# A change to a kernel

A Trainium2 kernel in raw Bass. Each change is traced through the code before it is run; then its result is given, and at the end why.

## The inputs

From the reference program:

~~~python
kernel_name = 'mk_adaln_d2_jaxref_r8_555c92'
~~~

The reference program's inputs, by name, type and shape:

~~~text
L0_attn_x: float32 [2, 1024, 128]
L0_attn_wqkv: float32 [128, 3072]
L0_attn_wo: float32 [1024, 128]
L0_ffn_w1s: float32 [128, 512]
L0_ffn_w2s: float32 [128, 512]
L0_ffn_w3s: float32 [512, 128]
L0_ffn_W1: float32 [8, 128, 512]
L0_ffn_W2: float32 [8, 128, 512]
L0_ffn_W3: float32 [8, 512, 128]
L0_ffn_Wg: float32 [128, 8]
L0_c: float32 [2, 128]
L0_wmod: float32 [128, 768]
L1_attn_wq: float32 [128, 128]
L1_attn_aq: float32 [16, 128]
L1_attn_bq: float32 [128, 16]
L1_attn_wk: float32 [128, 128]
L1_attn_ak: float32 [16, 128]
L1_attn_bk: float32 [128, 16]
L1_attn_wv: float32 [128, 128]
L1_attn_av: float32 [16, 128]
L1_attn_bv: float32 [128, 16]
L1_attn_wo: float32 [128, 128]
L1_attn_ao: float32 [16, 128]
L1_attn_bo: float32 [128, 16]
L1_ffn_gate_w: float32 [8, 128]
L1_ffn_w1: float32 [8, 128, 512]
L1_ffn_w2: float32 [8, 512, 128]
L1_c: float32 [2, 128]
L1_wmod: float32 [128, 768]
~~~

## The kernel

This version passes the check below. Parts that the changes do not touch are left out, as marked.

~~~python
from contextlib import ExitStack
import numpy as np
import concourse.bass as bass
from concourse import mybir
ALU = mybir.AluOpType
ACT = mybir.ActivationFunctionType
F32 = mybir.dt.float32
F16 = mybir.dt.float16
BF16 = mybir.dt.bfloat16
AX_X = mybir.AxisListType.X
P = 128
LAYERS = 2
B, S, D = 2, 1024, 128
TPB = S // P
NT = B * TPB
# ... lines 16 to 24 left out
RING = 4
BANK = 512
# ... lines 27 to 170 left out
def norm(block, buffers, c, layer, shift, scale, zeros=None, x_ready=None, ident_ready=None, mod_ready=None):
# ... lines 172 to 176 left out
    halves = [slice(b * TPB, (b + 1) * TPB) for b in range(B)]
# ... lines 178 to 188 left out
    def _(dve):
# ... lines 190 to 203 left out
        for i, half in enumerate(halves):
# ... lines 205 to 207 left out
            for q in range(2 * i, 2 * i + 2):
                part = slice(q * per_bank, (q + 1) * per_bank)
# ... lines 210 to 232 left out
def project_rope(core, c, b, wqkv, rope, Qp, Kp, V):
# ... lines 234 to 236 left out
    RING = QK
    LAG = 2
    with core.scope() as s:
# ... lines 240 to 280 left out
        def _(dve):
# ... lines 282 to 287 left out
            def rotate(t, a, first=False):
                for ch in range(QK):
# ... lines 290 to 299 left out
                    elif not first:
# ... lines 301 to 356 left out
def attend(core, c, U, Qp, Kp, V, ctxT, q_orders, k_heads):
    HW = P // U
    LOOPS = H // U // 2
    TILES = 2 * TPB
    tiles = [(a, i) for a in range(2) for i in ORDER]
    items = [(p, h) for p in range(TILES) for h in range(U)]
    N = len(items)
# ... lines 364 to 371 left out
    with core.scope() as s:
# ... lines 373 to 392 left out
        def steps(n, it, item_tasks, tile_tasks):
            for lag, task in item_tasks:
                m = n - lag
                if 0 <= m < N:
                    task(it, m)
                elif m < 0 and it is not FIRST:
                    task(it - 1, m + N)
            for lag, task in tile_tasks:
                m, turn = n - lag + 1, it
                if m < U:
                    if it is FIRST:
                        continue
                    m, turn = m + N, it - 1
# ... lines 406 to 408 left out
        def turns(eng, item_tasks, tile_tasks):
            for n in range(N):
                steps(n, FIRST, item_tasks, tile_tasks)
            with eng.Fori(1, LOOPS, 1) as it:
                for n in range(N):
                    steps(n, it, item_tasks, tile_tasks)
            for n in range(N, N + NORMALISE + 1):
# ... lines 416 to 433 left out
        def _(pe):
            def scores(it, n):
                p, h = items[n]
                a, i = tiles[p]
                if n % (N // 2) == 0:
                    pe.wait_ge(staged[a], (it + 1) * (16 * DMAS))
                pe.wait_ge(exped, it * N + n + 1)
# ... lines 441 to 449 left out
            def turn(it, n):
                p, h = items[n]
                pe.wait_ge(exped, it * N + n + 1 + 2)
# ... lines 453 to 484 left out
        def _(dve):
# ... lines 486 to 488 left out
            def row_max(it, n):
                p, h = items[n]
                dve.wait_ge(scored, it * N + n + 1)
                dve.tensor_reduce(negmax[:, n % 4:n % 4 + 1], score[n % 2][:, 0:width[p]], AX_X, ALU.max,
                                  negate=True).then_inc(maxed, 1)
            def invert(it, p):
                dve.wait_ge(exped, it * N + (p + 1) * U + 2)
# ... lines 496 to 508 left out
        def _(act):
# ... lines 510 to 513 left out
            def exponentials(it, n):
                p, h = items[n]
                act.wait_ge(maxed, it * N + n + 1)
# ... lines 517 to 582 left out
        before = s.sbuf("before", [P, P], F32)
# ... lines 584 to 692 left out
def finish_tokens(dve, c, r, step, sent, q, shared):
    part = slice(4 * q, 4 * q + 4)
# ... lines 695 to 832 left out
def shared_expert(core, c, w, first, acc, meanwhile, finish=None):
    CHUNKS = NT * P // BANK // 2
    TPC = BANK // P
    with core.scope() as s:
# ... lines 837 to 841 left out
        upped, gelued, multiplied, y_ready, taken = (
            s.sem(n) for n in ("upped", "gelued", "multiplied", "y_ready", "taken"))
# ... lines 844 to 878 left out
        def _(dve):
# ... lines 880 to 885 left out
            if finish is not None:
                for q in range(first):
                    finish(dve, taken, sent, q, acc[:, q * TPC:(q + 1) * TPC, :])
            for ch in range(CHUNKS):
                dve.wait_ge(y_ready, ch + 1)
                if finish is not None:
                    finish(dve, taken, sent, first + ch, y_ps[ch][:])
# ... lines 893 to 895 left out
ROWS = 64
SHIFT_ROW = 32
class Narrow:
    def __init__(self, s):
        self.QT = s.sbuf("QT", [P, B * H // 2, S], F16)
        self.KT = s.sbuf("KT", [P, B * H // 2, S], F16)
# ... lines 902 to 906 left out
def norm_and_weights(core, c, ins, w):
    RANK = 16
    with core.scope() as s:
# ... lines 910 to 922 left out
        def _(pool):
# ... lines 924 to 926 left out
            pool.memset(w.big[SHIFT_ROW:ROWS], BIG).then_inc(cleared, 1)
            pool.wait_ge(cleared, 3)
            pool.memset(w.big[ROWS + SHIFT_ROW:P], BIG).then_inc(cleared, 1)
            pool.wait_ge(cleared, 4)
        @block.scalar
        def _(act):
            act.wait_ge(cleared, 1)
            for part in range(2):
                for pair in range(4):
                    rows = c.identh[:].rearrange("r (a q d p) -> r a q d p", a=2, q=2, p=4)[:, :, 0, :, pair]\
                                      .unsqueeze(2).broadcast_to([P, 2, 2, HD1])
                    to = w.spread[:, 0, part, pair].rearrange("r (a s i d) -> r a s i d", a=2, i=2, d=HD1)
                    act.copy(to[:, :, 0:2, part, :], rows)
                    to = w.spread[:, 1, part, pair].rearrange("r (a i s d) -> r a i s d", a=2, s=2, d=HD1)
                    act.copy(to[:, :, part, :, :], rows)
        norm(block, buffers, c, 1, SA, CA)
        @block.sync
        def _(sp):
            for buffer, name in ((a_qkv, "a_qkv"), (b_qkv, "b_qkv"), (b_o, "b_o"), (w_qkv, "w_qkv")):
                sp.dma_start(buffer[:], ins["lora_" + name]).then_inc(loaded, 16)
            sp.dma_start(a_o[:].rearrange("k (g r d) -> k g r d", g=4, r=4),
                         ins["lora_a_o"].rearrange("k g (r z) -> k g r z", r=4)[:, :, :, 0:HD1]).then_inc(loaded, 16)
            padded = ins["lora_w_o"].rearrange("(r z) g d -> g r z d", r=4)
            for g in range(4):
                sp.dma_start(w_o[32 * g:32 * g + 32, :], padded[g, :, 0:HD1, :]).then_inc(loaded, 16)
        @block.tensor
        def _(pe):
            pe.wait_ge(loaded, 16 * LOADS)
            for j in range(3):
                pe.matmul(low_qkv[:, j, :], a_qkv[:, j, :], b_qkv[:, j, :], start=True, stop=True)
            pe.matmul(low_o[:], a_o[:], b_o[:], start=True, stop=True).then_inc(product, 1)
        @block.vector
        def _(dve):
            dve.wait_ge(loaded, 16 * LOADS)
            dve.wait_ge(product, 1)
            dve.scalar_tensor_tensor(out=w_qkv[:, 0:2], in0=low_qkv[:, 0:2], scalar=1.0 / RANK, in1=w_qkv[:, 0:2],
                                     op0=ALU.mult, op1=ALU.add)
            dve.scalar_tensor_tensor(out=w.wv[:], in0=low_qkv[:, 2], scalar=1.0 / RANK, in1=w_qkv[:, 2],
                                     op0=ALU.mult, op1=ALU.add)
            dve.scalar_tensor_tensor(out=w_o[:], in0=low_o[:], scalar=1.0 / RANK, in1=w_o[:],
                                     op0=ALU.mult, op1=ALU.add).then_inc(summed, 1)
            dve.wait_ge(summed, 1)
            for which, scale in ((0, float(HD1) ** -0.5), (1, 1.0)):
                for q in range(2):
                    dve.tensor_scalar(w.wqk[:, which].rearrange("k (a q d p) -> k q p a d", a=2, q=2, p=4)[:, q],
                                      w_qkv[:, which].rearrange("k (q p a d) -> k q p a d", a=2, q=2, p=4)[:, q],
                                      scale, None, ALU.mult)
            for b in range(B):
                dve.tensor_tensor(w.wo[:, b, :], w_o[:], c.gate_a[:, b, :], ALU.mult)
def attend_narrow(core, c, w):
    GROUPS = B * 4
    HALF = 4
    E_STEPS = [(0, j) for j in range(4)] + [(1, j) for j in range(8)]
    M_STEPS = [("diagonal", 0), (3, 0), (2, 0), (1, 0), ("diagonal", 1), (7, 1), (6, 1), (5, 1),
               (4, 0), (5, 0), (6, 0), (7, 0)]
    STEPS = len(E_STEPS)
    N = GROUPS * STEPS
    OFF = STEPS + 4
    PV_LAG, TURN, NORM, CTX, OUT = 2, STEPS, 4, 6, 8
    TOTAL = N + OFF + OUT + 1
    RINGS = 3
    SLOT_PARTS = ((0, 1, 0, 1), (0, 0, 1, 1))
    ROW_DMAS = 2 * 2 * 4
    WARM = 4
    SHIFT_DMAS = 2
    def last_of_half(e):
        return 0 <= e < N and e % STEPS in (3, STEPS - 1)
    def halves_before(e):
        return 2 * (e // STEPS) + (e % STEPS > 3)
    def columns(e):
        half, j = E_STEPS[e % STEPS]
        first = max(j - HALF * half, 0) * P
        return half, j, first, BANK - first
    def diagonal(e):
        half, j = E_STEPS[e % STEPS]
        return j >= HALF * half
    def diagonals_until(e):
        return sum(diagonal(k) for k in range(e + 1))
    taken_by, jobs_so_far = {}, WARM
    for u in range(TOTAL):
        e = u - OFF
        jobs_so_far += u < N
        for name, n, here in (("normed", halves_before(e - NORM), last_of_half(e - NORM)),
                              ("turned", halves_before(e - CTX), last_of_half(e - CTX) and (e - CTX) // STEPS % 4 == 3),
                              ("output", halves_before(e - OUT), last_of_half(e - OUT) and (e - OUT) // STEPS % 4 == 3)):
            if here:
                jobs_so_far += 1
                taken_by[name, n] = jobs_so_far
        jobs_so_far += u < N
# ... lines 1016 to 1021 stand in the diff
        PT = [s.sbuf(f"PT{i}", [P, 4, BANK], F32) for i in range(RINGS)]
        parts = [s.sbuf(f"parts{i}", [P, 2, 2, TPB, 3], F32) for i in range(2)]
        low = s.sbuf("low", [P, 2, 2 * TPB], F32)
        low_parts = [s.sbuf(f"low_parts{i}", [P, 2, 2, 2 * TPB], F16) for i in range(2)]
        shift = [s.sbuf(f"shift{i}", [8 * TPB, P], F16) for i in range(2)]
        ctx = [s.sbuf(f"ctx{i}", [P, BANK], F32) for i in range(2)]
        inv = [s.sbuf(f"inv{i}", [P, HALF, 4], F32) for i in range(2)]
        ctxn = s.sbuf("ctxn", [P, NT, D], F32)
        ctxT = s.sbuf("ctxT", [P, BANK], F32)
        mx = [s.psum(f"mx{i}", [P, 2, BANK]) for i in range(2)]
        st = [s.psum(f"st{i}", [P, BANK]) for i in range(RINGS)]
        pv = s.psum("pv", [P, BANK])
        (projected, hi_done, lo_done, moved, cleared, bordered, filled, taken, maxed, lowest, low_hi, low_lo,
         shifted, scored, exped, selected, pv_done, ctx_read, inverted) = (
            s.sem(n) for n in ("projected", "hi_done", "lo_done", "moved", "cleared", "bordered", "filled",
                               "taken", "maxed", "lowest", "low_hi", "low_lo", "shifted", "scored", "exped",
                               "selected", "pv_done", "ctx_read", "inverted"))
        rows_in = [[s.sem(f"rows_in{b}{q}") for q in range(2)] for b in range(B)]
        block = s.block()
        PROJ = [(b, half, which) for b in range(B) for half in range(2) for which in (1, 0)]
        MOVES = [(1, half, pair) for half in range(2) for pair in range(2)] + \
                [(which, half, pair) for pair in (2, 3) for half in range(2) for which in (1, 0)]
        JOBS = [("project", n) for n in range(4)] + [("move", n) for n in range(len(MOVES))] + \
               [("values", n) for n in range(4)] + [("project", n) for n in range(4, 8)]
        FIRST_JOBS = 8
        def moves_until(n):
            return sum(kind != "project" for kind, _ in JOBS[:n + 1])
        def wait_bank(eng, n):
            kind, k = JOBS[n - RINGS]
            eng.wait_ge(lo_done, k + 1) if kind == "project" else eng.wait_ge(moved, moves_until(n - RINGS))
        def load_rows(sp, b, q):
            tokens = slice(b * S, (b + 1) * S)
            for which, T in ((1, w.KT), (0, w.QT)):
                for a in range(2):
                    for slot, part in enumerate(SLOT_PARTS[which]):
                        row, r = ROWS * a + HD1 * slot, ROWS * a + 32 * q
                        pair = b * (H // 2) + 4 * q
                        sp.dma_start(T[row:row + HD1, pair:pair + 4, :], split[r:r + 32, part, which, tokens])\
                          .then_inc(rows_in[b][q], 16)
        def load_shift(sp, G):
            sp.wait_ge(taken, taken_by["lowest", G])
            for a in range(2):
                row = ROWS * a + SHIFT_ROW
                sp.dma_start(w.QT[row:row + 2, 2 * G:2 * G + 2, :],
                             shift[G % 2][4 * TPB * a:4 * TPB * (a + 1), :]).then_inc(shifted, 16)
        @block.sync
        def _(sp):
            sp.wait_ge(lo_done, 4)
            load_rows(sp, 0, 1)
            load_shift(sp, 0)
            sp.wait_ge(lo_done, 8)
            load_rows(sp, 1, 0)
            load_shift(sp, 1)
            load_rows(sp, 1, 1)
            for G in range(2, GROUPS):
                load_shift(sp, G)
        @block.gpsimd
        def _(pool):
            pool.memset(V[:], 0.0).then_inc(cleared, 1)
            pool.wait_ge(cleared, 1)
            pool.memset(V[:, :, :, HD1:HD1 + 1], 1.0).then_inc(cleared, 1)
            pool.wait_ge(cleared, 2)
            n = 0
            for T, value in ((w.QT, 0.0), (w.KT, float(np.array([BIG, BIG], np.float16).view(np.float32)[0]))):
                for a in range(2):
                    rows = slice(ROWS * a + SHIFT_ROW, ROWS * (a + 1))
                    pool.memset(T[rows, 4:].rearrange("p q k -> p (q k)").bitcast(F32), value).then_inc(bordered, 1)
                    n += 1
                    pool.wait_ge(bordered, n)
            for e in range(N):
                if diagonal(e):
                    pool.wait_ge(exped, 4 * (e + 1))
                    block_ = PT[e % RINGS][:, :, 0:P]
                    pool.affine_select(out=block_, in_=block_, compare_op=ALU.is_ge, fill=0.0, base=0,
                                       pattern=[[0, 4], [1, P]], channel_multiplier=-1).then_inc(selected, 1)
        @block.tensor
        def _(pe):
            def job(n):
                kind, k = JOBS[n]
                if n >= RINGS:
# ... lines 1102 to 1107 left out
                elif kind == "move":
# ... lines 1109 to 1125 left out
            def slot():
                nonlocal jobs
                if jobs >= 2:
                    pe.wait_ge(taken, jobs - 1)
                jobs += 1
                return mx[(jobs - 1) % 2]
# ... lines 1132 to 1138 left out
            def maxima(u, p):
                G, (kind, part) = u // STEPS, M_STEPS[u % STEPS]
                b, g = divmod(G, 4)
                out = slot()
                if p == 0 and G == 0 and u in (0, 4):
                    pe.wait_ge(moved, 2 if u == 0 else 4)
                    pe.wait_ge(taken, 2 if u == 0 else 4)
                if p == 0 and G == 1 and u % STEPS == 0:
                    pe.wait_ge(moved, len(MOVES))
                if p == 0 and G >= 2 and u % (2 * STEPS) == 0:
                    pe.wait_ge(rows_in[b][g // 2], 16 * ROW_DMAS)
                    pe.wait_ge(bordered, 4)
                if kind == "diagonal":
                    for a in range(2):
                        pe.matmul(out[:, a, :].rearrange("p (t k) -> p t k", t=HALF), c.identb[:],
                                  c.causal[:].unsqueeze(1).broadcast_to([P, HALF, P]), start=True, stop=False)
                    for k in range(HALF):
                        t = (part * HALF + k) * P
                        for a in range(2):
                            rows = slice(ROWS * a, ROWS * (a + 1))
                            last = pe.matmul(out[:, a, k * P:(k + 1) * P], w.QT[rows, 2 * G + p, t:t + P],
                                             w.KT[rows, 2 * G + p, t:t + P], start=False, stop=(k == HALF - 1))
                else:
                    k0, k1 = part * BANK, min(kind * P, (part + 1) * BANK)
                    for a in range(2):
                        rows = slice(ROWS * a, ROWS * (a + 1))
                        t = kind * P
                        last = pe.matmul(out[:, a, 0:k1 - k0], w.QT[rows, 2 * G + p, t:t + P],
                                         w.KT[rows, 2 * G + p, k0:k1], start=True, stop=True)
                last.then_inc(filled, 1)
            def scores(e, heads):
                G = e // STEPS
                half, j, first, width = columns(e)
                if e % STEPS == 0 and heads[0] == 0:
                    pe.wait_ge(shifted, 16 * SHIFT_DMAS * (G + 1))
                n = 4 * e + heads[-1]
                if n >= RINGS:
                    pe.wait_ge(exped, n - RINGS + 1)
                else:
                    pe.wait_ge(lo_done, len(PROJ))
                q0 = half * BANK + first
                k0 = j * P
                for h in heads:
                    rows = slice(ROWS * (h % 2), ROWS * (h % 2 + 1))
                    pair = 2 * G + h // 2
                    pe.matmul(st[(4 * e + h) % RINGS][:, 0:width], w.KT[rows, pair, k0:k0 + P],
                              w.QT[rows, pair, q0:q0 + width], start=True, stop=True).then_inc(scored, 1)
            def turn_lowest(G):
                out = slot()
                pe.wait_ge(low_lo, G + 1)
                pe.matmul(out[0:8 * TPB, 0, 0:P], low_parts[G % 2][:].rearrange("p a s t -> p (a s t)"), c.identh[:],
                          start=True, stop=True).then_inc(filled, 1)
            def turn_context(n):
                out = slot()
                pe.wait_ge(ctx_read, n + 1)
                for k in range(HALF):
                    last = pe.transpose(out[:, 0, k * P:(k + 1) * P], ctx[n % 2][:, k * P:(k + 1) * P], c.identf[:])
                last.then_inc(filled, 1)
            def turn_normed(n):
                out = slot()
                b, half = n // 8, n % 2
                pe.wait_ge(taken, taken_by["normed", n])
                for k in range(HALF):
                    last = pe.transpose(out[:, 0, k * P:(k + 1) * P], ctxn[:, b * TPB + half * HALF + k, :], c.identf[:])
                last.then_inc(filled, 1)
            def output(n):
                out = slot()
                b, half = n // 8, n % 2
                pe.wait_ge(taken, taken_by["turned", n])
                for k in range(HALF):
                    last = pe.matmul(out[:, 0, k * P:(k + 1) * P], ctxT[:, k * P:(k + 1) * P], w.wo[:, b, :],
                                     start=True, stop=True)
                last.then_inc(filled, 1)
            def products(e):
                b, g = divmod(e // STEPS, 4)
                half, j, first, width = columns(e)
                pe.wait_ge(exped, 4 * (e + 1))
                if diagonal(e):
                    pe.wait_ge(selected, diagonals_until(e))
                if j == 0 and halves_before(e) > 0:
                    pe.wait_ge(ctx_read, halves_before(e))
                for r in range(4):
# ... lines 1221 to 1226 stand in the diff
                    job(FIRST_JOBS + u)
                if 0 <= e < N:
# ... lines 1229 to 1234 stand in the diff
                    turn_context(halves_before(e - NORM))
                if last_of_half(e - CTX) and (e - CTX) // STEPS % 4 == 3:
                    turn_normed(halves_before(e - CTX))
                if last_of_half(e - OUT) and (e - OUT) // STEPS % 4 == 3:
                    output(halves_before(e - OUT))
                if 0 <= e - PV_LAG < N:
                    products(e - PV_LAG)
                if 0 <= e < N:
# ... lines 1243 to 1248 stand in the diff
        def _(act):
            for n, (kind, k) in enumerate(JOBS):
                act.wait_ge(projected, n + 1)
                src = st[n % RINGS]
                if kind == "project":
                    b, half, which = PROJ[k]
                    t0 = b * S + half * BANK
                    act.copy(split[:, 0, which, t0:t0 + BANK], src[:]).then_inc(hi_done, 1)
                elif kind == "move":
                    which, half, pair = MOVES[k]
                    to = (w.QT, w.KT)[which][:, pair, half * BANK:(half + 1) * BANK]
                    if which == 1:
                        act.activation(to, src[:], ACT.Identity, bias=w.big[:]).then_inc(moved, 1)
                    else:
                        act.copy(to, src[:]).then_inc(moved, 1)
                else:
                    act.copy(V[:, 4 * k:4 * k + 4, :, 0:HD1],
                             src[:].rearrange("p (t h d) -> p t h d", t=4, h=H)).then_inc(moved, 1)
            for e in range(N + PV_LAG):
                if e < N:
                    half, j, first, width = columns(e)
                    if e >= RINGS:
                        act.wait_ge(pv_done, e - RINGS + 1)
                    for r in range(4):
                        n = 4 * e + r
                        act.wait_ge(scored, n + 1)
                        act.activation(PT[e % RINGS][:, r, 0:width], st[n % RINGS][:, 0:width], ACT.Exp)\
                           .then_inc(exped, 1)
                if last_of_half(e - PV_LAG):
                    n = halves_before(e - PV_LAG)
                    act.wait_ge(pv_done, e - PV_LAG + 1)
                    if n >= 2:
                        act.wait_ge(taken, taken_by["normed", n - 2])
                    act.copy(ctx[n % 2][:], pv[:]).then_inc(ctx_read, 1)
        @block.vector
        def _(dve):
            for i in range(2):
                dve.memset(parts[i][:], 3e38).then_inc(maxed, 1)
            def low_part(k):
                b, half, which = PROJ[k]
                n = JOBS.index(("project", k))
                dve.wait_ge(hi_done, k + 1)
                t0 = b * S + half * BANK
                dve.tensor_tensor(split[:, 1, which, t0:t0 + BANK], st[n % RINGS][:],
                                  split[:, 0, which, t0:t0 + BANK], ALU.subtract).then_inc(lo_done, 1)
            for k in range(4):
                low_part(k)
            jobs = 0
            def slot():
                nonlocal jobs
                dve.wait_ge(filled, jobs + 1)
                jobs += 1
                return mx[(jobs - 1) % 2]
            for n in range(WARM):
                half, pair = divmod(n, 2)
                dve.tensor_copy(w.QT[:, pair, half * BANK:(half + 1) * BANK], slot()[:, 0, :]).then_inc(taken, 1)
            def maxima(u, p):
                G, (kind, part) = u // STEPS, M_STEPS[u % STEPS]
                if u == 0 and p == 0:
                    dve.wait_ge(maxed, 2)
                if u % STEPS == 0 and p == 0 and G >= 2:
                    dve.wait_ge(lowest, G - 1)
                heads = parts[G % 2][:, :, p]
                src = slot()
                if kind == "diagonal":
                    dve.tensor_reduce(heads[:, :, HALF * part:HALF * (part + 1), 0],
                                      src[:].rearrange("p a (t k) -> p a t k", t=HALF), AX_X, ALU.max,
                                      negate=True).then_inc(taken, 1)
                else:
                    width = min(kind * P - part * BANK, BANK)
                    dve.tensor_reduce(heads[:, :, kind, 1 + part], src[:, :, 0:width], AX_X, ALU.max,
                                      negate=True).then_inc(taken, 1)
            def combine(G):
                dve.wait_ge(taken, jobs)
                if G >= 1:
                    dve.wait_ge(low_lo, G)
                if G >= 2:
                    dve.wait_ge(filled, taken_by["lowest", G - 2])
                dve.tensor_reduce(low[:], parts[G % 2][:].rearrange("p a q t k -> p a (q t) k"), AX_X, ALU.min)\
                   .then_inc(lowest, 1)
# ... lines 1329 to 1334 left out
            def take_shift(G):
# ... lines 1336 to 1338 left out
                dve.tensor_copy(shift[G % 2][:], src[0:8 * TPB, 0, 0:P]).then_inc(taken, 1)
            def normalise(n):
                b, g, half = n // 8, n // 2 % 4, n % 2
                src = slot()[:, 0, :].rearrange("p (t r d) -> p t r d", t=HALF, r=4)
                if n >= 2:
                    dve.wait_ge(taken, taken_by["normed", n - 2])
# ... lines 1345 to 1347 left out
                dve.tensor_tensor(ctxn[:, t0:t0 + HALF, 32 * g:32 * g + 32].rearrange("p t (r d) -> p t r d", r=4),
                                  src[:, :, :, 0:HD1], inv[n % 2][:].unsqueeze(3).broadcast_to([P, HALF, 4, HD1]),
                                  ALU.mult).then_inc(taken, 1)
            def take_turned(n):
                src = slot()
                dve.tensor_copy(ctxT[:], src[:, 0, :]).then_inc(taken, 1)
            def add_output(n):
# ... lines 1355 to 1358 left out
                dve.tensor_tensor(xs, src[:, 0, :], xs, ALU.add).then_inc(taken, 1)
            for u in range(TOTAL):
                e = u - OFF
                if u < N:
# ... lines 1363 to 1369 left out
                if u < N:
                    maxima(u, 1)
                if u >= TURN and (u - TURN) % STEPS == 0 and u - TURN < N:
                    take_shift((u - TURN) // STEPS)
                if u < N and u % STEPS == STEPS - 1:
# ... lines 1375 to 1377 left out
class Choice:
    def __init__(self, core, s):
        self.token = s.sbuf("token", [P, B, NE, 2], mybir.dt.uint32)
        nc = core.nc
        self.rows = nc.dram_tensor("rows", [NT * P, D + NE], F32).ap()
# ... lines 1383 to 1386 left out
def route_experts_choice(core, c, ins, r, out):
    UNROLL = 3
    with core.scope() as s:
# ... lines 1390 to 1427 left out
        def _(sp):
# ... lines 1429 to 1437 left out
            sp.dma_start(r.rows.rearrange("(t p) c -> p t c", p=P), row[:]).then_inc(stored, 16)
# ... lines 1439 to 1574 left out
def chosen_experts(core, c, ins, r, out):
    LOOPS = NE // RING
    TILES = B * 2
    out_rows = out.rearrange("b s d -> (b s) d")
    with core.scope() as s:
        rows = [s.sbuf(f"rows{i}", [P, TILES, D + NE], F32) for i in range(RING)]
# ... lines 1581 to 1599 left out
        def _(pool):
            def index(e, i):
                return bass.IndirectOffsetOnAxis(ap=r.token[:, i // 2, e, i % 2:i % 2 + 1], axis=0)
            def gather(e):
                if e >= RING:
                    pool.wait_ge(y_copied, e - RING + 1 + 2)
                for i in range(TILES):
                    pool.indirect_dma_start(out=rows[e % RING][:, i, :], out_offset=None, in_=r.rows,
# ... lines 1608 to 1622 left out
        def _(pe):
            def turn(it, k):
# ... lines 1625 to 1627 left out
                for i in range(TILES):
                    last = pe.transpose(xT_ps[k % 2][:, i * P:(i + 1) * P], rows[k % RING][:, i, 0:D], c.identf[:])
# ... lines 1630 to 1671 left out
        def _(dve):
# ... lines 1673 to 1679 left out
            def y_copy(it, k):
# ... lines 1681 to 1683 left out
                for i in range(TILES):
                    last = dve.scalar_tensor_tensor(out=y_out[k][:, i, :], in0=y_ps[k % 2][:, i, :],
                                                    scalar=rows[k][:, i, bass.ds(D + e, 1)],
# ... lines 1687 to 1796 left out
~~~

## The check

Each version is built for the chip and then run in the instruction-level simulator with its race detector on. The run must end, and the outputs must be finite and agree with the reference within bounds. A version can fail by a data race, a semaphore race, a deadlock, NaN or inf, wrong values, a read of memory that it has not written, or a refusal by the build. The simulator fills memory that was never written with NaN and refuses most reads of bytes that still belong to an earlier tile. The race detector takes semaphore waits and drains, with what follows from them, as order. Queue order serves between TensorE's matmuls and transposes, except in the row-tile case below; on another engine it does not order a compute instruction's write after an earlier compute instruction's read, whatever the distance. It also counts as data races, when nothing orders them, two engines on one PSUM bank and 32-partition quadrant, reads included; two matmuls from different row tiles of one tiling mode into one bank and quadrant; and two Pool instructions in which different Q7 cores both read or both write the same 16 partitions, the cores being counted from each operand's start partition. A wait on an engine's compute instruction covers its earlier compute instructions. Most reads of SBUF or PSUM bytes last written under another tensor's name are refused, padding included.

## Change 1, to the kernel above

~~~diff
--- before.py
+++ after.py
@@ -1016,6 +1016,8 @@
         if u >= TURN and (u - TURN) % STEPS == 0 and u - TURN < N:
             jobs_so_far += 1
             taken_by["lowest", (u - TURN) // STEPS] = jobs_so_far
+        if u == N - 1:
+            last_maximum = jobs_so_far
     with core.scope() as s:
         split = s.sbuf("split", [P, 2, 2, B * S], F16)
         V = s.sbuf("V", [P, NT, H, 32], F32)
@@ -1221,6 +1223,11 @@
                     last = pe.matmul(pv[32 * r:32 * r + 32, first:BANK], V[:, b * TPB + j, 4 * g + r, :],
                                      PT[e % RINGS][:, r, 0:width], start=(j == 0), stop=(j == HALF * half + 3))
                 last.then_inc(pv_done, 1)
+            def unread(u, a):
+                rows = slice(ROWS * a, ROWS * (a + 1))
+                if u == N:
+                    pe.wait_ge(taken, last_maximum)
+                pe.matmul(mx[a][:, 1, :], w.QT[rows, -1, 0:P], w.KT[rows, -1, 0:BANK], start=True, stop=True)
             for u in range(TOTAL):
                 e = u - OFF
                 if FIRST_JOBS + u < len(JOBS):
@@ -1229,6 +1236,9 @@
                     scores(e, (0, 1))
                 if u < N:
                     maxima(u, 0)
+                elif e < N:
+                    unread(u, 0)
+                    unread(u, 1)
                 if 0 <= e < N:
                     scores(e, (2,))
                 if last_of_half(e - NORM):
@@ -1243,6 +1253,9 @@
                     scores(e, (3,))
                 if u < N:
                     maxima(u, 1)
+                elif e < N:
+                    unread(u, 0)
+                    unread(u, 1)
                 if u >= TURN and (u - TURN) % STEPS == 0 and u - TURN < N:
                     turn_lowest((u - TURN) // STEPS)
         @block.scalar
~~~

### Trace

1. Hunks in order.
 - Hunk 1: in the counting loop, `if u == N - 1: last_maximum = jobs_so_far`. A Python constant only.
 - Hunk 2: new `unread(u, a)` on TensorE. At `u == N` it waits on `taken`. It multiplies `w.QT[rows, -1, 0:P]` by `w.KT[rows, -1, 0:BANK]` into `mx[a][:, 1, :]` and increments nothing.
 - Hunk 3: an `elif e < N` after `maxima(u, 0)` calls `unread(u, 0)` and `unread(u, 1)`.
 - Hunk 4: the same after `maxima(u, 1)`, ahead of `turn_lowest`.

2. Constants. `GROUPS` = 8, `STEPS` = 12, `N` = 96, `OFF` = 16, `TOTAL` = 96 + 16 + 8 + 1 = 121, `TURN` = 12. The new branch runs where u >= 96 and u - 16 < 96, so u = 96..111, with e = 80..95. That is 16 trips of four matmuls, 64 in all. Pairs are indexed `2 * G + p` with G at most 7, and the second dimension has `B * H // 2` entries. Four heads per group and four groups per batch give H = 16, hence 16 pairs, and -1 names pair 15. NumPy-like indexing is the stated convention. Whether the builder takes a negative integer there is not settled by any printed line, so a small chance of refusal stays.

3. Is `last_maximum` the right count? At u = 95 the loop adds one for `maxima(95, 0)`, any context job, then one for `maxima(95, 1)`. A "lowest" job needs (95 - 12) % 12 == 0; 83 % 12 = 11, so none is added. `jobs_so_far` is then exactly the job number of `maxima(95, 1)`. VectorE raises `taken` once per job, so `taken >= last_maximum` means that the last maximum has been read out of `mx`.

4. Can that wait hang? At u = 96 TensorE has already issued every job up to `maxima(95, 1)`, with its `filled` increment. VectorE reaches that job's `taken` on those fills alone, in the printed lines. `combine(7)` and `take_shift(7)` come later. The cycle question closes: nothing VectorE needs for that count stands behind the new wait. Some of its lines in the u loop are left out, but the job order they must follow is fixed by the count.

5. PSUM destinations. `mx` holds 2 tiles × 2 banks, `st` 3, `pv` 1: eight banks. `mx[0][:, 1, :]` and `mx[1][:, 1, :]` are one bank each, and 512 fp32 columns fit a bank. After u = 95 every other user takes the half with index 0: `out[0:8 * TPB, 0, 0:P]`, `out[:, 0, k * P:(k + 1) * P]`, and on VectorE `slot()[:, 0, :]`, `src[:, 0, :]`, `src[0:8 * TPB, 0, 0:P]`. No engine reads the half with index 1 again. The last VectorE read of it is the maximum covered by step 3.

6. Row tiles. The Trainium skill's PSUM page says that two TensorE writes from different row tiles may not meet in one bank and quadrant. `maxima` wrote `out[:, a, ...]` from row tile 64*a, so `mx[0][:, 1]` was last written from rows 64..127, and `unread(96, 0)` writes it from rows 0..63. The last of those maxima completed, raised `filled`, was read, and raised `taken`, on which `pe.wait_ge(taken, last_maximum)` waits. Afterwards a = 0 always goes to `mx[0]` and a = 1 always to `mx[1]`, so each bank keeps one row tile. No conflict arises there.

7. Operand legality. The stationary operand is [64, 128] and the moving one [64, 512], both F16 in SBUF, with start partitions 0 or 64, output on 128 PSUM partitions. This is the same shape of access as in `maxima`. `start=True` clears bits only in its own bank, so `pv` and `st` groups keep theirs.

8. Are the operand bytes written? Pair 15 is read in full by `maxima(u, 1)` for G = 7, u = 84..95, whose waits `rows_in[b][g // 2]` and `bordered` were met at u = 72 for G = 6 (b = 1, g // 2 = 1). So no byte is unwritten. `KT` pair 15 has no later writer in the printed code.

9. Who still writes `QT` pair 15? `load_shift` does: `sp.dma_start(w.QT[row:row + 2, 2 * G:2 * G + 2, :], shift[G % 2]...)` with `row = ROWS * a + SHIFT_ROW`. For G = 7 this is pairs 14 and 15, partitions 32..33 and 96..97, all S tokens. It overlaps `w.QT[rows, -1, 0:P]` at tokens 0..127 for both values of a. The question becomes whether each `unread` is ordered against these two DMAs.

10. The DMA's start: `sp.wait_ge(taken, taken_by["lowest", G])`. For G = 7 the lowest job falls at u = 12 + 84 = 96. On TensorE, `turn_lowest(7)` stands at the end of u = 96, behind all four matmuls of that trip. Its `filled` increment covers those earlier reads, VectorE copies `shift`, raises `taken`, and the DMA goes. The u = 96 reads are therefore before the write.

11. The DMA's end as seen by TensorE: the only wait on `shifted` is in `scores`, `if e % STEPS == 0 and heads[0] == 0: pe.wait_ge(shifted, 16 * SHIFT_DMAS * (G + 1))`. For G = 7 that is e = 84, u = 100, value 256. At u = 100 it stands ahead of `unread(100, 0)`, so trips 100..111 read after the write.

12. The trips between, u = 97, 98, 99 (e = 81, 82, 83). `scores(e, ...)` there waits on `exped` only, since 81 % 12 = 9, 10, 11 follow. `unread` waits on nothing, because `u == N` is false. `products` waits on `exped` and, in the diagonal steps, on `selected` for steps of group 6, and none of these follows from `load_shift(7)`. Slots for context jobs wait on `taken`, which does not wait for `shifted` at 256. In the other direction, SP waits only for `taken` of job lowest 7, raised without regard to anything TensorE issues at u = 97 or later.

13. Could another wait close it? If TensorE at u = 97 had to wait for the DMA, that would need `shifted` at 256, and this appears only in step 11. If the DMA had to wait for u = 99, it would need a later `filled` or `taken` value, and it has none. So twelve matmuls, six per row tile, read partitions 32..33 or 96..97 of `QT` pair 15 while two DMAs may be writing them. In the version before, the reads of pair 15 between lowest 7 and the `shifted` wait did not exist: `maxima` had ended at u = 95.

14. Effect on values. The product goes to banks that nobody reads, so outputs would stay right whichever bytes are seen. The unordered read and write on SBUF remains nevertheless.

15. Weighing. Counts, banks, row tiles and the new wait close. The fault is the SBUF overlap between `unread` at u = 97..99 and `load_shift(7)`, unordered by semaphores on every schedule, which the race detector is expected to report. A refusal of index -1 would be met earlier but is only a slight possibility. The forecast is a data race.

Verdict before the run: it fails with a data race (chance of passing: 5 in 100).

### Result

The version was refused by the build.

~~~text
IndexError: index -1 for dimension 1 is out of range [0, 16) for [128, 16, 1024]. Note bass does not support negative indexing.
  line 1746, in block1: attend_narrow(core, c, w)
  line 1099, in attend_narrow: @block.tensor
  line 1240, in _: unread(u, 0)
  line 1230, in unread: pe.matmul(mx[a][:, 1, :], w.QT[rows, -1, 0:P], w.KT[rows, -1, 0:BANK], start=True, stop=True)
~~~

## Trying a fix

The message gives index -1, dimension 1, range [0, 16) and shape [128, 16, 1024]. Line 1230, the matmul in `unread`, subscripts `w.QT` and `w.KT` with -1; hunk 2 added it. Their dimension 1 is `B * H // 2` = 16, and negative indices are refused. Line 1240 is the first call, `unread(u, 0)`, reached while building u = 96. Step 2 left this refusal open. A repair must supply an index from 0 to 15. Writing 15 would keep the race of steps 9 to 13: `load_shift(7)` writes pairs 14 and 15 while u = 97..99 reads. Pair 0 serves both needs: its last printed writer is `load_shift(0)`, whose end `scores(0, (0, 1))` awaits. Both -1 subscripts stand on this line; `heads[-1]` indexes a Python tuple.

~~~diff
--- before.py
+++ after.py
@@ -1228,5 +1228,5 @@
                 if u == N:
                     pe.wait_ge(taken, last_maximum)
-                pe.matmul(mx[a][:, 1, :], w.QT[rows, -1, 0:P], w.KT[rows, -1, 0:BANK], start=True, stop=True)
+                pe.matmul(mx[a][:, 1, :], w.QT[rows, 0, 0:P], w.KT[rows, 0, 0:BANK], start=True, stop=True)
             for u in range(TOTAL):
                 e = u - OFF
~~~

Index 0 lies in [0, 16), so the refusal goes. All 64 matmuls now read pair 0, disjoint from the pairs 14 and 15 that `load_shift(7)` writes, so the hidden race closes too. Shapes, row tiles, banks and the `last_maximum` wait stay as traced. Pair 0 is written in full, as its scores showed long before. The remaining risk is a left-out line that uses the second half of `mx` late; a pass is likely. Chance of passing: 91 in 100.

The patched version passed the check.

The run confirms that non-negative indices build and that the patched version passes; it was not run on a chip. The patch cures the refusal without adding order. It gives up reading the last pair and reads pair 0. The race expected with index 15 was never run. Another mend, which was not run either, is index 15 in both operands with a wait for `shifted` at 256 before the reads from u = 97 on.

## Why change 1 failed

The builder does not take a negative integer as a tensor index; the error text itself states that rule. It is applied while the instruction's access pattern is built, so building ends before any ordering is examined. Before the change, the printed tensor accesses of `maxima` and `scores` computed the pair as `2 * G + p` or `2 * G + h // 2`, which stays non-negative and in range.

The trace in hindsight. Step 2 took "NumPy-like indexing" to extend to negative integers and left only "a small chance of refusal". The printed lines index these tensors with non-negative values such as `2 * G + p`, so the new form deserved the main weight, although the printed code alone did not state the rule.

Step 15 ranked a race that needs a running program above a refusal that would come first.

Steps 9 to 13 rest on -1 meaning pair 15. With that reading the lack of a wait on `shifted` between u = 97 and 99 follows from the printed lines, but no program with that pair was built, so the race was not run. The patched version avoids it by reading pair 0, whose shift rows were waited for at e = 0.

To carry over. Where a change to a raw Bass kernel indexes a tensor with a negative integer, treat it as out of range for the builder, whatever NumPy would do, and settle that before reasoning about which bytes it would reach.
